# A change to a kernel

A Trainium2 kernel in raw Bass. Each change is traced through the code before it is run; then its result is given, and at the end why.

## The inputs

The reference program's inputs, by name, type and shape:

~~~text
L0_attn_x: float32 [4, 2048, 256]
L0_attn_sin: float32 [1369, 16]
L0_attn_cos: float32 [1369, 16]
L0_attn_w_qkv: float32 [256, 768]
L0_attn_b_qkv: float32 [768]
L0_attn_w_proj: float32 [256, 256]
L0_attn_b_proj: float32 [256]
L0_ffn_w_gate: float32 [704, 256]
L0_ffn_w_up: float32 [704, 256]
L0_ffn_w_down: float32 [256, 704]
~~~

## The kernel

This version passes the check below. Parts that the changes do not touch are left out, as marked.

~~~python
from contextlib import ExitStack
import concourse.bass as bass
from concourse import mybir
F32 = mybir.dt.float32
BF16 = mybir.dt.bfloat16
F32R = mybir.dt.float32r
I32 = mybir.dt.int32
ALU = mybir.AluOpType
ACT = mybir.ActivationFunctionType
AX = mybir.AxisListType
P = 128
B, N, C = 4, 2048, 256
H, DH = 16, 16
HALF = DH // 2
G = B * H
ROPE = 1369
PRE = N - ROPE
FF = 704
FH = FF // 2
BLK = 16
CT = C // P
CHUNK = 512
CHUNKS = N // CHUNK
NCH = B * CHUNKS
KT = N // P
TILES = B * KT
SCALE = 0.25
EPS = 1e-5
PARTS = 2
STACK = 3 * DH
MROWS = 3
ROWS = MROWS + STACK
SROW = 64
UNROLL = 4
FK = [(0, 128), (128, 128), (256, FH - 256)]
FULL, LESS = (0, 1, 3, 4), (2, 5)
BELOW = 1.0 + 2.0 ** -22
ROUND = 1.5 * 2.0 ** 22
EXPONENT = 0x7F800000
TILES_S = KT * CHUNKS
S_BANKS, T_BANKS, O_BANK = 3, 4, 7
W_STEPS = (0, 3, 5)
AHEAD = 20
M_AFTER = 51
VAR_STEPS = 6
LN_STEPS = 6
class Turn:
    def __init__(self, eng, i):
        self.eng, self.i, self.products = eng, i, {}
    def __mul__(self, k):
        if k not in self.products:
            self.products[k] = self.eng.snap(self.i * k)
        return self.products[k]
class At:
    def __init__(self, i, c):
        self.i, self.c, self.u = i, c, c % UNROLL
    def times(self, k, plus=0):
        return self.i * (UNROLL * k) + (self.c * k + plus)
    def back(self, steps):
        return At(self.i, self.c - steps)
    def static(self, c):
        return isinstance(self.i, int) and self.c == c
    def quad(self, k, plus=0):
        return self.i * k + (self.c // UNROLL * k + plus)
def wait_after(eng, sem, value):
    if not isinstance(value, int) or value > 0:
        eng.wait_ge(sem, value)
def run_straight(total, stages):
    for s in range(total + max(lag for lag, _ in stages)):
        for lag, fn in stages:
            if 0 <= s - lag < total:
                fn(At(0, s - lag))
def run_steps(eng, total, stages):
    longest = max(lag for lag, _ in stages)
    first = -(-(longest + UNROLL) // UNROLL) * UNROLL
    last = total // UNROLL * UNROLL
    def straight(s):
        for lag, fn in stages:
            if 0 <= s - lag < total:
                fn(At(0, s - lag))
    if last - first < UNROLL:
        first = last = total + longest
    for s in range(first):
        straight(s)
    if last > first:
        with eng.Fori(0, (last - first) // UNROLL) as register:
            i = Turn(eng, register)
            for u in range(UNROLL):
                for lag, fn in stages:
                    fn(At(i, first + u - lag))
        for s in range(last, total + longest):
            straight(s)
def t_place(g, i):
    return 1 + g * (TILES_S + 1) + i + (i > M_AFTER)
def m_place(g):
    return 0 if g == 0 else 1 + (g - 1) * (TILES_S + 1) + M_AFTER + 1
def t_bank(place):
    return S_BANKS + place % T_BANKS
def norm_group(n, alone):
    if n.u != 3:
        return None
    if alone:
        return (n.back(-8), slice(4, 8)) if isinstance(n.i, int) and n.c >= TILES - 8 else None
    return n, slice(0, 8 if n.c >= 8 else 4)
def each_head(fn):
    for g in range(G):
        fn(At(0, g))
def layer_kernel(nc, x, xT, sinT, cosT, w_qk, w_v, b_qk, b_v, w_proj, b_proj, w_gate, w_up, w_down, eye, out):
    nc.disable_value_cache = True
    ctx = ExitStack()
    with ctx:
        def sb(name, shape, dt=F32):
            return ctx.enter_context(nc.sbuf_tensor(name, shape, dt))
        def sem(name):
            return ctx.enter_context(nc.semaphore(name))
        qk_dram = nc.dram_tensor("qk_parts", (B, 4, PARTS, 2, 8, HALF, N), F32, kind="Internal").ap()
        qk_heads = qk_dram.rearrange("b (m k) j s h d t -> (b m) k j s h d t", k=2)
        att_dram = nc.dram_tensor("att", (G, DH + 1, N), F32, kind="Internal").ap()
        inv_dram = nc.dram_tensor("inverse_sums", (G, N), F32, kind="Internal").ap()
        ps = ctx.enter_context(nc.psum_tensor("ps", [P, 8, 512], F32))
# ... lines 121 to 133 left out
        qst = [sb(f"qst{i}", [SROW + STACK, N], F32R) for i in range(2)]
        kst = [sb(f"kst{i}", [SROW + STACK, N], F32R) for i in range(2)]
        v_view = v_all[:, :].rearrange("p (b h t d) -> p b h t d", b=B, h=H, t=KT)
        def carve(start=0):
            at = [start]
            def take(words, pattern=None, dt=F32, **dims):
                a = arena[:, at[0]:at[0] + words]
                at[0] += words
                assert at[0] <= arena_words
                if dt != F32:
                    a = a.bitcast(dt)
                return a.rearrange(pattern, **dims) if pattern else a
            return take
        take = carve()
# ... lines 148 to 154 left out
        wqk = take(CT * 2 * C, "p (c n) -> p c n", c=CT)
        wv = take(CT * C, "p (c n) -> p c n", c=CT)
        bqk = take(4)
        phase_a_end = arena_words - 2 * (4 * KT + 4 * KT)
        WIDTHS = (6 * C, 6 * C, 2 * FF)
        w_nat, w_am, w_sc, w_inv, w_at = [], [], [], [], B * H * KT * DH // 2
        for words in WIDTHS:
            w_nat.append(v_all[:, w_at:w_at + words])
            w_at += words
            for small in (w_am, w_sc, w_inv):
                small.append(v_all[:, w_at:w_at + words // BLK])
                w_at += words // BLK
        w_m = v_all[:, w_at:w_at + max(WIDTHS)]
        take = carve(phase_a_end)
        mx = [take(KT * 4, "p (q c) -> p q c", c=4) for _ in range(2)]
        nm = [take(KT) for _ in range(2)]
        res = [take(KT) for _ in range(2)]
        mp = [take(MROWS * KT // 2, "p (j q) -> p j q", dt=BF16, q=KT) for _ in range(2)]
        take = carve(m_rows_start)
        m_rows = [take(P)[0:MROWS * KT] for _ in range(2)]
        take = carve()
        pt = [take(N) for _ in range(2)]
        vs = [take(KT * 32, "p (t d) -> p t d", t=KT) for _ in range(2)]
        ost = [take(CHUNK) for _ in range(2)]
        sum_t = [take(KT) for _ in range(4)]
        at_r = [take(CT * P, "p (c t) -> p c t", c=CT) for _ in range(4)]
        sm_r = [take(CT * P, "p (c t) -> p c t", c=CT) for _ in range(4)]
        xr_r = [take(C) for _ in range(4)]
        y_r = [take(C) for _ in range(4)]
        x1_r = [take(C) for _ in range(4)]
        xh_r = [take(C) for _ in range(4)]
        xm_r = [take(C) for _ in range(2)]
        xhT_r = [take(C, "p (c t) -> p c t", c=CT) for _ in range(2)]
        y2_r = [take(C) for _ in range(4)]
        o_r = [take(C) for _ in range(4)]
        hT_r = [take(6 * P, "p (k t) -> p k t", k=6) for _ in range(2)]
        bn = take(48, "p (t s) -> p t s", s=6)
        std, rstd, shift, ln_t, ln_d, sums, var = (take(8) for _ in range(7))
        x_am, x_sc, x_inv = ([take(C // BLK) for _ in range(2)] for _ in range(3))
        h_am, h_sc, h_inv = ([take(FF // BLK) for _ in range(2)] for _ in range(3))
        hh_r = [v_all[:, i * FF:(i + 1) * FF] for i in range(4)]
        hm_r = [v_all[:, (4 + i) * FF:(5 + i) * FF] for i in range(2)]
        e_r = [v_all[:, (6 + i) * FF:(7 + i) * FF] for i in range(2)]
        ident_in, wa_in, tab_in, wp_in = (sem(n) for n in ("ident_in", "wa_in", "tab_in", "wp_in"))
        wffn_in = [sem(f"wffn_in{i}") for i in range(3)]
        xt_in = [sem(f"xt_in{i}") for i in range(2)]
        s_in = [sem(f"s_in{i}") for i in range(2)]
        t_in = [sem(f"t_in{i}") for i in range(2)]
        m_in = [sem(f"m_in{i}") for i in range(2)]
        sum_in = [sem(f"sum_in{i}") for i in range(4)]
        c_in = [sem(f"c_in{i}") for i in range(4)]
# ... lines 206 to 210 left out
        wt_psum, wt_out, b_const, bias_psum, bias_done = (sem(n) for n in (
            "wt_psum", "wt_out", "b_const", "bias_psum", "bias_done"))
        qk_psum, qk_out, v_psum, v_out = (sem(n) for n in ("qk_psum", "qk_out", "v_psum", "v_out"))
        rot_ready, rotsin, t1_done, qr_done, hi_done, parts_ready = (sem(n) for n in (
            "rot_ready", "rotsin", "t1_done", "qr_done", "hi_done", "parts_ready"))
        s_psum, s_done, neg_max, m_step, m_split = (sem(n) for n in ("s_psum", "s_done", "neg_max", "m_step", "m_split"))
        mt_psum, mt_out, t_psum, p_ready = (sem(n) for n in ("mt_psum", "mt_out", "t_psum", "p_ready"))
        pv_step, v_staged, o_out, inverted = (sem(n) for n in ("pv_step", "v_staged", "o_out", "inverted"))
# ... lines 219 to 228 left out
        LEFT = FF - 5 * P
        block = ctx.enter_context(nc.Block())
        @block.sync
        def _(sp):
            def load_rows(dst, src, loaded):
                sp.dma_start(dst[:, 0:5, :], src[0:5 * P, :].rearrange("(r p) c -> p r c", p=P)).then_inc(loaded, 16)
                sp.dma_start(dst[0:LEFT, 5, :], src[5 * P:FF, :]).then_inc(loaded, 16)
            def load_x(n):
                wait_after(sp, v_psum, n.times(2, -2))
                sp.dma_start(xt[n.u % 2], xT.rearrange("(c p) t -> p c t", p=P)[:, :, bass.ds(n.times(CHUNK), CHUNK)]
                             ).then_inc(xt_in[n.u % 2], 16)
# ... lines 240 to 256 left out
            def load_rows_of(row, slot, bm, h8, loaded):
                heads = qk_heads[bm]
                q_rows, k_rows = (t[:, :].bitcast(F32) for t in (qst[slot], kst[slot]))
                sp.dma_start(k_rows[row:row + DH, :], heads[1, 0, :, h8]).then_inc(loaded, 16)
                sp.dma_start(k_rows[row + DH:row + 3 * DH, :], heads[1, 0:2, :, h8]).then_inc(loaded, 16)
                sp.dma_start(q_rows[row:row + 2 * DH, :], heads[0, 0:2, :, h8]).then_inc(loaded, 16)
                sp.dma_start(q_rows[row + 2 * DH:row + 3 * DH, :], heads[0, 0, :, h8]).then_inc(loaded, 16)
            def load_s(bm, h8):
                load_rows_of(SROW, h8 % 2, bm, h8, s_in[h8 % 2])
            def load_t(bm, h8):
                load_rows_of(MROWS, h8 % 2, bm, h8, t_in[h8 % 2])
            def store_parts(n):
                sp.wait_ge(parts_ready, n.times(1, 1))
                dst = qk_dram[n.quad(1)].rearrange("m j s h d t -> j (s h d) m t")
                for j, part in enumerate((hi[n.c % 2], qx[n.c % 3])):
                    sp.dma_start(dst[j, :, :, n.u * CHUNK:(n.u + 1) * CHUNK], part).then_inc(parts_out[n.c % 2], 16)
            def load_later_x(n):
                if not n.static(0) and not n.static(1):
                    load_x(n)
            def load_first_stack(n):
                if n.static(NCH - 3):
                    for p in range(2):
                        sp.wait_ge(parts_out[p], 16 * PARTS * CHUNKS // 2)
                    load_s(0, 0)
                    load_t(0, 0)
                    load_s(0, 1)
            run_straight(NCH, [(0, load_later_x), (3, store_parts), (3, load_first_stack)])
            for p in range(2):
                sp.wait_ge(parts_out[p], 16 * PARTS * NCH // 2)
            def load_maxima(g):
                sp.wait_ge(mt_out, g + 1)
                for j in range(MROWS):
                    sp.dma_start(qst[g % 2][j:j + 1, :].bitcast(F32),
                                 m_rows[g % 2][j * KT:(j + 1) * KT, :]).then_inc(m_in[g % 2], 16)
            load_maxima(0)
            def head(bm, c):
                g = bm * 8 + c if isinstance(bm, int) else G // 2
                g1, g2, g3, bm_t, bm_s = (k if isinstance(bm, int) else sp.snap(k) for k in (
                    bm * 8 + (c - 1), bm * 8 + (c - 2), bm * 8 + (c - 3), bm + (c + 1) // 8, bm + (c + 2) // 8))
                if g < G - 1:
                    if g >= 1:
                        sp.wait_ge(t_psum, bm * (8 * TILES_S) + c * TILES_S)
                    load_t(bm_t, (c + 1) % 8)
                if g < G - 2:
                    sp.wait_ge(s_psum, bm * (8 * TILES_S) + (c + 1) * TILES_S)
                    load_s(bm_s, (c + 2) % 8)
                if 1 <= g <= G:
                    sp.wait_ge(o_out, bm * 8 + c)
                    for qb in range(CHUNKS):
                        sp.dma_start(att_dram[g1, :, qb * CHUNK:(qb + 1) * CHUNK],
                                     ost[(c - 1) % 2][32 * qb:32 * qb + DH + 1, :]).then_inc(o_store[(c - 1) % 2], 16)
                if 2 <= g <= G + 1:
                    if g >= 6:
                        sp.wait_ge(inv_out[(c - 2) % 4], bm * 32 + 16 * ((c - 6) // 4 + 1))
                    sp.wait_ge(o_store[c % 2], bm * (64 * CHUNKS) + 16 * CHUNKS * ((c - 2) // 2 + 2))
                    sp.dma_start(sum_t[(c - 2) % 4], att_dram[g2, DH, :].rearrange("(p t) -> p t", p=P)
                                 ).then_inc(sum_in[(c - 2) % 4], 16)
                if g >= 3:
                    sp.wait_ge(inverted, bm * 8 + (c - 2))
                    sp.dma_start(inv_dram[g3].rearrange("(p t) -> p t", p=P), sum_t[(c - 3) % 4]
                                 ).then_inc(inv_out[(c - 3) % 4], 16)
                if g < G - 1:
                    load_maxima(g + 1)
# ... lines 320 to 328 left out
            def load_tile(b, q, c):
                if not isinstance(q, int):
                    sp.wait_ge(y_done, b * KT + q * 4 + (c - 3))
                for ct in range(CT):
                    heads, tokens = slice(ct * 8, ct * 8 + 8), bass.ds(q * (4 * P) + c * P, P)
                    sp.dma_start(at_r[c][:, ct], att_v[b, heads, 0:DH, tokens]).then_inc(c_in[c], 16)
                    sp.dma_start(sm_r[c][:, ct], inv_v[b, heads, tokens].unsqueeze(1).broadcast_to([8, DH, P])
                                 ).then_inc(c_in[c], 16)
                sp.dma_start(xr_r[c], x[bass.ds(b * N + q * (4 * P) + c * P, P), :]).then_inc(c_in[c], 16)
# ... lines 338 to 341 left out
            for p in range(2):
                sp.wait_ge(o_store[p], 16 * CHUNKS * (G // 2 + 1))
            for p in range(4):
                sp.wait_ge(inv_out[p], 16 * G // 4)
# ... lines 346 to 353 left out
        def _(pe):
            def transpose_weights(w):
# ... lines 356 to 361 left out
                for k, (a, r) in enumerate(groups):
# ... lines 363 to 369 left out
                    else:
                        for j, (f0, nf) in enumerate(FK):
                            mm = nc.tensor.transpose(ps[0:nf, 6 + n % 2, j * P:j * P + P],
                                                     wd_n[:, r, a * FH + f0:a * FH + f0 + nf], ident[:, :])
                    mm.then_inc(wt_psum, 1)
            def weights(n):
                for w in range(3):
                    if n.static(W_STEPS[w]):
                        transpose_weights(w)
                if n.static(W_STEPS[2]):
                    pe.wait_ge(wp_in, 48)
                    pe.wait_ge(prep, 6)
                    wait_after(pe, wt_out, 12)
                    for c in range(CT):
                        mm = nc.tensor.matmul(ps[:, 6, 0:C], bv_cols[:, c], wp[:, c], start=(c == 0), stop=(c == CT - 1))
                    mm.then_inc(bias_psum, 1)
            pe.wait_ge(wa_in, 48)
            def project(n):
                p = n.u % 2
                pe.wait_ge(xt_in[p], n.quad(32, 16 * (n.u // 2 + 1)))
                for m in range(4):
                    wait_after(pe, qk_out, n.times(4, m - 3))
                    for c in range(CT):
                        mm = nc.tensor.matmul(ps[:, m, :], wqk[:, c, m * P:(m + 1) * P], xt[p][:, c],
                                              start=(c == 0), stop=(c == CT - 1))
                    mm.then_inc(qk_psum, 1)
                for v in range(2):
                    wait_after(pe, v_out, n.times(2, v - 1))
                    for t in range(2):
                        for c in range(CT):
                            mm = nc.tensor.matmul(ps[:, 4 + v, t * C:(t + 1) * C],
                                                  xt[p][:, c, (2 * v + t) * P:(2 * v + t + 1) * P], wv[:, c],
                                                  start=(c == 0), stop=(c == CT - 1))
                    mm.then_inc(v_psum, 1)
            run_straight(NCH, [(0, project), (2, weights)])
            pe.wait_ge(qk_out, 4 * NCH)
            pe.wait_ge(prep, 6)
            def s_tile(g, i):
                if i == 0:
                    pe.wait_ge(s_in[g.u % 2], g.quad(128, 64 * (g.u // 2 + 1)))
                n = g.c * TILES_S + i
                if n >= S_BANKS:
                    pe.wait_ge(s_done, n - S_BANKS + 1)
                qt, kc = i // CHUNKS, i % CHUNKS
                q, k = qst[g.u % 2], kst[g.u % 2]
                nc.tensor.matmul(ps[:, n % S_BANKS, :], q[SROW:SROW + STACK, qt * P:(qt + 1) * P],
                                      k[SROW:SROW + STACK, kc * CHUNK:(kc + 1) * CHUNK], start=True, stop=True
                                 ).then_inc(s_psum, 1)
            def t_bank_free(place):
                back = place - T_BANKS
                if back == m_place(G):
                    back -= T_BANKS
                if back < 0:
                    return
                g, i = divmod(back - 1, TILES_S + 1)
                if back == 0 or i == M_AFTER + 1:
                    pe.wait_ge(mt_out, 1 if back == 0 else g + 2)
                else:
                    pe.wait_ge(p_ready, g * TILES_S + i - (i > M_AFTER) + 1)
            def m_tile(g):
                pe.wait_ge(m_split, g + 1)
                t_bank_free(m_place(g))
                nc.tensor.transpose(ps[0:MROWS * KT, t_bank(m_place(g)), 0:P // 2].bitcast(BF16),
                                    mp[g % 2].rearrange("p j q -> p (j q)"), ident16[:, :]).then_inc(mt_psum, 1)
            def t_tile(g, kb, qb):
                i = kb * CHUNKS + qb
                if i == 0:
                    pe.wait_ge(t_in[g.u % 2], g.quad(128, 64 * (g.u // 2 + 1)))
                    pe.wait_ge(m_in[g.c % 2], 16 * MROWS * (g.c // 2 + 1))
                t_bank_free(t_place(g.c, i))
                nc.tensor.matmul(ps[:, t_bank(t_place(g.c, i)), :], kst[g.u % 2][0:ROWS, kb * P:(kb + 1) * P],
                                 qst[g.u % 2][0:ROWS, qb * CHUNK:(qb + 1) * CHUNK],
                                 start=True, stop=True).then_inc(t_psum, 1)
            def pv(g, kb):
                if kb == 0:
                    pe.wait_ge(v_staged, g.times(1, 1))
                    wait_after(pe, o_out, g.times(1))
                pe.wait_ge(p_ready, g.times(TILES_S, CHUNKS * (kb + 1)))
                for qb in range(CHUNKS):
                    mm = nc.tensor.matmul(ps[32 * qb:32 * qb + 32, O_BANK, :], vs[g.u % 2][:, kb, :],
                                          pt[kb % 2][:, qb * CHUNK:(qb + 1) * CHUNK],
                                          start=(kb == 0), stop=(kb == KT - 1))
                mm.then_inc(pv_step, 1)
            def head(g):
                nxt, after = g.back(-1), g.back(-2)
                for kb in range(KT):
                    for qb in range(CHUNKS):
                        t_tile(g, kb, qb)
                        i = kb * CHUNKS + qb + AHEAD
                        if i < TILES_S and not g.static(G - 1):
                            s_tile(nxt, i)
                        elif i >= TILES_S and not g.static(G - 1) and not g.static(G - 2):
                            s_tile(after, i - TILES_S)
                        if kb * CHUNKS + qb == M_AFTER and not g.static(G - 1):
                            m_tile(g.c + 1)
                    if kb:
                        pv(g, kb - 1)
                    elif not g.static(0):
                        pv(g.back(1), KT - 1)
            for i in range(TILES_S):
                s_tile(At(0, 0), i)
            for i in range(AHEAD):
                s_tile(At(0, 1), i)
                if i == 7:
                    m_tile(0)
            pe.wait_ge(b_const, 2)
            pe.wait_ge(v_out, 2 * NCH)
            pe.wait_ge(bias_done, 1)
            each_head(head)
            pv(At(0, G - 1), KT - 1)
            pe.wait_ge(o_out, G)
            pe.wait_ge(s_done, G * TILES_S)
            def proj(n):
                pe.wait_ge(att_n, n.times(1, 1))
                wait_after(pe, y_done, n.times(1))
                for ct in range(CT):
                    mm = nc.tensor.matmul(ps[:, 0, 0:C], at_r[n.u][:, ct], wp[:, ct], start=(ct == 0), stop=(ct == CT - 1))
                mm.then_inc(proj_psum, 1)
            def xT_tile(n):
                pe.wait_ge(xh_done, n.times(1, 1))
                wait_after(pe, xhT_out, n.times(1))
                wait_after(pe, hT_out, n.times(2, -4))
                for ct in range(CT):
                    mm = nc.tensor.transpose(ps[:, 1, C + ct * P:C + (ct + 1) * P],
                                             xh_r[n.u][:, ct * P:(ct + 1) * P], ident[:, :])
                mm.then_inc(xhT_psum, 1)
            def hT_tile(n):
                pe.wait_ge(hq_done, n.times(2, 2))
                wait_after(pe, hT_out, n.times(2))
                if not (isinstance(n.i, int) and n.c + 2 >= TILES):
                    pe.wait_ge(xhT_out, n.times(1, 3))
                for bank, tiles in ((1, LESS), (6, FULL)):
                    for j, k in enumerate(tiles):
                        f0, nf = k // 3 * FH + FK[k % 3][0], FK[k % 3][1]
                        mm = nc.tensor.transpose(ps[0:nf, bank, j * P:(j + 1) * P], hh_r[n.u][:, f0:f0 + nf], ident[:, :])
                    mm.then_inc(hT_psum, 1)
            def gate_up(n):
                pe.wait_ge(xhT_out, n.times(1, 1))
                for hf in range(2):
                    wait_after(pe, h_done, n.times(2, hf - 1))
                    for ct in range(CT):
                        for w, bank in ((wgT, 2 + 2 * hf), (wuT, 3 + 2 * hf)):
                            mm = nc.tensor.matmul(ps[:, bank, 0:FH], xhT_r[n.u % 2][:, ct], w[:, ct, hf * FH:(hf + 1) * FH],
                                                  start=(ct == 0), stop=(ct == CT - 1))
                    mm.then_inc(gu_psum, 1)
            def down(n):
                wait_after(pe, y2_done, n.times(1))
                for j, k in enumerate(LESS + FULL):
                    if j in (0, len(LESS)):
                        pe.wait_ge(hT_out, n.times(2, 1 + (j > 0)))
                    nf = FK[k % 3][1]
                    mm = nc.tensor.matmul(ps[:, 7, 0:C], hT_r[n.u % 2][0:nf, j], wdT[0:nf, k],
                                          start=(j == 0), stop=(j == 5))
                mm.then_inc(dn_psum, 1)
            run_steps(pe, TILES, [(7, xT_tile), (2, proj), (7, gate_up), (9, hT_tile), (9, down)])
        @block.scalar
        def _(act):
            def weights_out(step):
                for w in range(3):
                    if not step.static(W_STEPS[w]):
                        continue
                    for k in range(4):
# ... lines 532 to 537 left out
                        else:
# ... lines 539 to 541 left out
                            nc.scalar.activation(wdT[0:nf, 3 * hf + 2, r * P:(r + 1) * P], ps[0:nf, 6 + n % 2, 2 * P:3 * P],
                                                 ACT.Copy).then_inc(wt_out, 1)
            act.wait_ge(prep, 3)
            act.wait_ge(wa_in, 48)
            def v_out_of_psum(n):
                for v in range(2):
                    k0 = n.u * 4 + 2 * v
                    dst = v_all[:, bass.ds(n.quad(H * KT * DH), H * KT * DH)].rearrange("p (h t d) -> p t h d", h=H, t=KT)
                    nc.scalar.activation(dst[:, k0:k0 + 2], ps[:, 4 + v, :].rearrange("p (t h d) -> p t h d", t=2, h=H),
                                         ACT.Copy).then_inc(v_out, 1)
            def qk_out_of_psum(n):
                p = n.u % 2
                if n.c >= 3:
                    act.wait_ge(parts_out[(n.c - 3) % 2], 16 * PARTS * ((n.c - 3) // 2 + 1))
                for m in range(4):
                    act.wait_ge(qk_psum, n.times(4, m + 1))
                    nc.scalar.activation(qx[n.c % 3][:, m], ps[:, m, :], ACT.Identity, bias=bqk[:, m:m + 1],
                                         scale=1.0 if m % 2 else SCALE).then_inc(qk_out, 1)
                    if m == 0 and not n.static(0):
                        v_out_of_psum(n.back(1))
                act.wait_ge(qk_out, n.times(4, 4))
                wait_after(act, qr_done, n.times(1, -1))
                for a, b in ((0, 64), (64, 0)):
                    nc.scalar.activation(rot[p][a:a + 64], qx[n.c % 3][b:b + 64], ACT.Copy).then_inc(rot_ready, 1)
            run_straight(NCH, [(0, qk_out_of_psum), (2, weights_out)])
            act.wait_ge(v_psum, 2 * NCH)
            v_out_of_psum(At(0, NCH - 1))
            act.sem_inc(o_store[0], 16 * CHUNKS)
            act.sem_inc(o_store[1], 16 * CHUNKS)
            def maxima(g):
                act.wait_ge(mt_psum, g + 1)
                if g >= 2:
                    act.wait_ge(m_in[g % 2], 16 * MROWS * (g // 2))
                nc.scalar.activation(m_rows[g % 2], ps[0:MROWS * KT, t_bank(m_place(g)), 0:P // 2].bitcast(BF16), ACT.Copy
                                     ).then_inc(mt_out, 1)
            def out_of_psum(g):
                act.wait_ge(pv_step, g.times(KT, KT))
                act.wait_ge(o_store[g.u % 2], g.quad(32 * CHUNKS, 16 * CHUNKS * (g.u // 2 + 1)))
                nc.scalar.activation(ost[g.u % 2], ps[:, O_BANK, :], ACT.Copy).then_inc(o_out, 1)
            def head(g):
                for kb in range(KT):
                    wait_after(act, pv_step, g.times(KT, kb - 1))
                    for qb in range(CHUNKS):
                        i = kb * CHUNKS + qb
                        act.wait_ge(t_psum, g.times(TILES_S, i + 1))
                        nc.scalar.activation(pt[kb % 2][:, qb * CHUNK:(qb + 1) * CHUNK],
                                             ps[:, t_bank(t_place(g.c, i)), :], ACT.Exp).then_inc(p_ready, 1)
                        if not g.static(0) and kb == 1 and qb == 0:
                            out_of_psum(g.back(1))
                        if i == M_AFTER and not g.static(G - 1):
                            maxima(g.c + 1)
            maxima(0)
            each_head(head)
            out_of_psum(At(0, G - 1))
            def norm1(n):
                act.wait_ge(ln_step, n.quad(LN_STEPS, LN_STEPS))
                wait_after(act, y2_done, n.times(1, -3))
                nc.scalar.activation(x1_r[n.u], y_r[n.u], ACT.Identity, bias=shift[:, n.u:n.u + 1],
                                     scale=rstd[:, n.u:n.u + 1]).then_inc(x1_done, 1)
            def norm2(n):
                act.wait_ge(ln_step, n.quad(LN_STEPS, 3 * LN_STEPS))
                wait_after(act, out_st[n.u], n.quad(16))
                nc.scalar.activation(o_r[n.u], y2_r[n.u], ACT.Identity, bias=shift[:, 4 + n.u:5 + n.u],
                                     scale=rstd[:, 4 + n.u:5 + n.u]).then_inc(o_done, 1)
            def store_out(n):
                act.wait_ge(o_done, n.times(1, 1))
                act.dma_start(out[bass.ds(n.times(P), P), :], o_r[n.u]).then_inc(out_st[n.u], 16)
            def xT_out(n):
                act.wait_ge(xhT_psum, n.times(1, 1))
                wait_after(act, gu_psum, n.times(2, -2))
                nc.scalar.activation(xhT_r[n.u % 2], ps[:, 1, C:2 * C].rearrange("p (c t) -> p c t", c=CT),
                                     ACT.Copy).then_inc(xhT_out, 1)
            def hT_out_of_psum(n):
                wait_after(act, dn_psum, n.times(1, -1))
                nf = FK[2][1]
                act.wait_ge(hT_psum, n.times(2, 1))
                nc.scalar.activation(hT_r[n.u % 2][0:nf, 0:2], ps[0:nf, 1, 0:2 * P].rearrange("p (k t) -> p k t", k=2),
                                     ACT.Copy).then_inc(hT_out, 1)
                act.wait_ge(hT_psum, n.times(2, 2))
                nc.scalar.activation(hT_r[n.u % 2][:, 2:6], ps[:, 6, :].rearrange("p (k t) -> p k t", k=4), ACT.Copy
                                     ).then_inc(hT_out, 1)
            def silu(n):
                wait_after(act, h_done, n.times(2, -2))
                for hf in range(2):
                    act.wait_ge(gu_psum, n.times(2, hf + 1))
                    nc.scalar.activation(e_r[n.u % 2][:, hf * FH:(hf + 1) * FH], ps[:, 2 + 2 * hf, 0:FH], ACT.Silu
                                         ).then_inc(e_done, 1)
            def deviation(n, alone):
                if group := norm_group(n, alone):
                    e, cols = group
                    act.wait_ge(var_step, e.quad(VAR_STEPS, VAR_STEPS))
                    nc.scalar.activation(std[:, cols], var[:, cols], ACT.Sqrt).then_inc(std_done, 1)
            run_steps(act, TILES, [
# ... lines 635 to 639 left out
        def _(dve):
            def quantise(jobs):
                def v(a):
                    return a.rearrange("p (b e) -> p b e", e=BLK)
                def bc(a, blocks):
                    return a.unsqueeze(2).broadcast_to([P, blocks, BLK])
# ... lines 646 to 648 left out
                for j, k in order:
                    for x, xn, m, am, sc, inv, step, at, blocks in jobs[j:j + 1]:
                        if k > 1:
                            dve.wait_ge(step, at({3: 1, 4: 2}.get(k, k - 1)))
                        if k == 1:
                            ins = nc.vector.tensor_reduce(am, v(x), AX.X, ALU.max, apply_absolute_value=True)
# ... lines 655 to 666 left out
                        else:
                            ins = nc.vector.tensor_tensor(xn, xn, m, ALU.add)
                        ins.then_inc(step, 1)
            def quantise_weights(w):
                if w == 0:
                    dve.wait_ge(w_pad, 1)
                wait_after(dve, w_quant, 2 * w)
                dve.wait_ge(wffn_in[w], 32 if w < 2 else 16)
                quantise([(w_nat[w], w_nat[w], w_m[:, 0:WIDTHS[w]], w_am[w], w_sc[w], w_inv[w], w_step,
                           lambda k: 8 * w + k, WIDTHS[w] // BLK)])
# ... lines 677 to 685 left out
            dve.wait_ge(wp_in, 48)
            nc.vector.tensor_copy(bv_cols[:, :, :], bv_t.unsqueeze(2).broadcast_to([P, CT, P])).then_inc(prep, 1)
            dve.wait_ge(prep, 6)
            def times_cos(n):
                x = qx[n.c % 3]
                dve.wait_ge(rot_ready, n.times(2, 2))
                nc.vector.tensor_tensor(x, x, cos_t[:, n.u * CHUNK:(n.u + 1) * CHUNK].unsqueeze(1)
                                        .broadcast_to([P, 4, CHUNK]), ALU.mult).then_inc(t1_done, 1)
            def rope_and_high(n):
                p, x = n.u % 2, qx[n.c % 3]
                dve.wait_ge(rotsin, n.times(1, 1))
                dve.wait_ge(t1_done, n.times(1, 1))
                nc.vector.tensor_tensor(x, x, rot[p], ALU.add).then_inc(qr_done, 1)
                dve.wait_ge(qr_done, n.times(1, 1))
                if n.c >= 2:
                    dve.wait_ge(parts_out[p], 16 * PARTS * (n.c // 2))
                nc.vector.tensor_copy(hi[p].bitcast(F32R), x).then_inc(hi_done, 1)
            def later_weights(n):
                for w in (1, 2):
                    if n.static(W_STEPS[w]):
                        quantise_weights(w)
            run_straight(NCH, [(1, rope_and_high), (0, times_cos), (0, later_weights)])
            dve.wait_ge(bias_psum, 1)
            nc.vector.tensor_tensor(bp_bc[:, :], ps[:, 6, 0:C], bp_bc[:, :], ALU.add).then_inc(bias_done, 1)
            def maxima(g):
                for i in range(TILES_S):
                    n = g.c * TILES_S + i
                    dve.wait_ge(s_psum, n + 1)
                    nc.vector.tensor_reduce(mx[g.u % 2][:, i // 4, i % 4:i % 4 + 1], ps[:, n % S_BANKS, :], AX.X, ALU.max
                                            ).then_inc(s_done, 1)
                    if i == TILES_S - 1:
                        dve.wait_ge(s_done, n + 1)
                        nc.vector.tensor_reduce(nm[g.u % 2], mx[g.u % 2], AX.X, ALU.max, negate=True).then_inc(neg_max, 1)
                    if i == 47 and g.c >= 4:
                        invert_sums(g.back(4))
            def invert_sums(g):
                dve.wait_ge(sum_in[g.u], g.quad(16, 16))
                nc.vector.reciprocal(sum_t[g.u], sum_t[g.u]).then_inc(inverted, 1)
            each_head(maxima)
            for g in range(G - 4, G):
                invert_sums(At(0, g))
            dve.wait_ge(pv_step, G * KT)
            dve.wait_ge(o_out, G)
            def variance(n, alone):
                group = norm_group(n, alone)
                if not group:
                    return
                e, cols = group
                at = lambda k: e.quad(VAR_STEPS, k)
                g_bn, g_var, g_sums, g_d = bn[:, cols], var[:, cols], sums[:, cols], ln_d[:, cols]
                if cols.start == 0:
                    dve.wait_ge(y_step, e.times(1, 1))
                if cols.stop == 8:
                    dve.wait_ge(y2_step, e.back(8).times(1, 1))
                nc.vector.tensor_tensor(g_d, g_bn[:, :, 1], g_bn[:, :, 4], ALU.subtract).then_inc(var_step, 1)
                nc.vector.tensor_tensor(g_var, g_bn[:, :, 2], g_bn[:, :, 5], ALU.add).then_inc(var_step, 1)
# ... lines 742 to 749 left out
            def inverse_std(n, alone):
# ... lines 751 to 755 left out
                def link(k, ins):
                    ins.then_inc(ln_step, 1)
                    dve.wait_ge(ln_step, e.quad(LN_STEPS, k))
                dve.wait_ge(std_done, e.quad(1, 1))
                if cols.start == 0:
                    wait_after(dve, x1_done, e.times(1, -3))
                if cols.stop == 8:
                    wait_after(dve, o_done, e.back(8).times(1, -3))
                link(1, nc.vector.reciprocal(sd, sd))
                link(2, nc.vector.tensor_tensor(t, sd, sd, ALU.mult))
# ... lines 766 to 770 left out
            def residual1(n):
                dve.wait_ge(proj_psum, n.times(1, 1))
                dve.wait_ge(xb_done, n.times(1, 1))
                wait_after(dve, x1_done, n.times(1, -3))
                nc.vector.tensor_tensor(y_r[n.u], ps[:, 0, 0:C], xr_r[n.u], ALU.add).then_inc(y_done, 1)
                dve.wait_ge(y_done, n.times(1, 1))
                nc.vector.bn_stats(bn[:, n.u], y_r[n.u]).then_inc(y_step, 1)
            def residual2(n):
                dve.wait_ge(dn_psum, n.times(1, 1))
                wait_after(dve, o_done, n.times(1, -3))
                nc.vector.tensor_tensor(y2_r[n.u], ps[:, 7, 0:C], x1_r[n.u], ALU.add).then_inc(y2_done, 1)
                dve.wait_ge(y2_done, n.times(1, 1))
                nc.vector.bn_stats(bn[:, 4 + n.u], y2_r[n.u]).then_inc(y2_step, 1)
            def job_x(n):
                p = n.u % 2
                dve.wait_ge(x1_done, n.times(1, 1))
                wait_after(dve, xhT_psum, n.times(1, -3))
                wait_after(dve, xh_done, n.times(1, -1))
                return (x1_r[n.u], xh_r[n.u], xm_r[p], x_am[p], x_sc[p], x_inv[p], xq_step, lambda k: n.times(8, k), C // BLK)
            def job_h(n):
                p = n.u % 2
                wait_after(dve, hq_done, n.times(2, -2))
                dve.wait_ge(h_done, n.times(2, 2))
                return (hh_r[n.u], hh_r[n.u], hm_r[p], h_am[p], h_sc[p], h_inv[p], hq_step, lambda k: n.times(8, k), FF // BLK)
            def quantise_xh(n):
                quantise([job_x(n)] + ([job_h(n.back(2))] if n.c >= 2 else []))
            def quantise_last_h(n):
                if n.static(TILES - 2) or n.static(TILES - 1):
                    quantise([job_h(n)])
            def silu_up(n):
                wait_after(dve, hT_psum, n.times(2, -6))
                for hf in range(2):
                    cols = slice(hf * FH, (hf + 1) * FH)
                    dve.wait_ge(e_done, n.times(2, hf + 1))
                    nc.vector.tensor_tensor(hh_r[n.u][:, cols], ps[:, 3 + 2 * hf, 0:FH], e_r[n.u % 2][:, cols],
                                            ALU.mult).then_inc(h_done, 1)
# ... lines 807 to 811 left out
        def _(pool):
            nc.gpsimd.memset(wg_n[LEFT:P, 5, :], 0.0)
            nc.gpsimd.memset(wu_n[LEFT:P, 5, :], 0.0).then_inc(w_pad, 1)
            def round_weights(w):
                pool.wait_ge(w_step, 8 * w + 8)
                v, sc = w_nat[w].rearrange("p (b e) -> p b e", e=BLK), w_sc[w].unsqueeze(2)
                nc.gpsimd.tensor_tensor(w_nat[w], w_nat[w], w_m[:, 0:WIDTHS[w]], ALU.subtract).then_inc(w_quant, 1)
                pool.wait_ge(w_quant, 2 * w + 1)
                nc.gpsimd.tensor_tensor(v, v, sc.broadcast_to([P, WIDTHS[w] // BLK, BLK]), ALU.mult).then_inc(w_quant, 1)
            round_weights(0)
            pool.wait_ge(prep, 4)
            def times_sin(n):
                p = n.u % 2
                pool.wait_ge(rot_ready, n.times(2, 2))
                nc.gpsimd.tensor_tensor(rot[p], rot[p], sin_t[:, n.u * CHUNK:(n.u + 1) * CHUNK].unsqueeze(1)
                                        .broadcast_to([P, 4, CHUNK]), ALU.mult).then_inc(rotsin, 1)
            def low_part(n):
                x = qx[n.c % 3]
                pool.wait_ge(hi_done, n.times(1, 1))
                nc.gpsimd.tensor_tensor(x, x, hi[n.u % 2], ALU.subtract).then_inc(parts_ready, 1)
            def later_weights(n):
                for w in (1, 2):
                    if n.static(W_STEPS[w]):
                        round_weights(w)
            run_straight(NCH, [(0, times_sin), (1, low_part), (0, later_weights)])
            pool.wait_ge(parts_ready, NCH)
            for p in range(2):
                pool.wait_ge(parts_out[p], 16 * PARTS * NCH // 2)
            for s in range(2):
                mm = nc.gpsimd.memset(kst[s][0:MROWS, :].bitcast(F32), 1.0)
            mm.then_inc(b_const, 1)
            pool.wait_ge(b_const, 1)
            nc.gpsimd.memset(ones[:, :], 1.0)
            for p in range(2):
                nc.gpsimd.memset(vs[p][:, :, DH + 1:], 0.0)
                mm = nc.gpsimd.memset(vs[p][:, :, DH:DH + 1], 1.0)
            mm.then_inc(b_const, 1)
            pool.wait_ge(v_out, 2 * NCH)
            pool.wait_ge(b_const, 2)
            def stage_v(g):
                nc.gpsimd.tensor_copy(vs[g.u % 2][:, :, 0:DH], v_all[:, bass.ds(g.times(KT * DH), KT * DH)]
                                      .rearrange("p (t d) -> p t d", t=KT)).then_inc(v_staged, 1)
            def split_maxima(g):
                p, first = g.u % 2, 3 * g.c
# ... lines 856 to 864 left out
            each_head(split_maxima)
            pool.wait_ge(bias_done, 1)
            pool.wait_ge(pv_step, G * KT)
            def normalise(n):
                pool.wait_ge(c_in[n.u], n.quad(80, 80))
                nc.gpsimd.tensor_tensor(at_r[n.u], at_r[n.u], sm_r[n.u], ALU.mult).then_inc(att_n, 1)
                nc.gpsimd.tensor_tensor(xr_r[n.u], xr_r[n.u], bp_bc[:, :], ALU.add).then_inc(xb_done, 1)
            def rounded(t, m, sc, step, at, done, blocks):
                v = t.rearrange("p (b e) -> p b e", e=BLK)
                nc.gpsimd.tensor_tensor(t, t, m, ALU.subtract).then_inc(step, 1)
                pool.wait_ge(step, at)
                nc.gpsimd.tensor_tensor(v, v, sc.unsqueeze(2).broadcast_to([P, blocks, BLK]), ALU.mult).then_inc(done, 1)
            def round_x(n):
                pool.wait_ge(xq_step, n.times(8, 8))
                rounded(xh_r[n.u], xm_r[n.u % 2], x_sc[n.u % 2], xr_step, n.times(1, 1), xh_done, C // BLK)
            def round_h(n):
                p, nb = n.u % 2, FH // BLK
                for hf in range(2):
                    cols = slice(hf * FH, (hf + 1) * FH)
                    pool.wait_ge(hq_step, n.times(8, 8))
                    rounded(hh_r[n.u][:, cols], hm_r[p][:, cols], h_sc[p][:, hf * nb:(hf + 1) * nb], hr_step,
                            n.times(2, hf + 1), hq_done, nb)
            run_steps(pool, TILES, [(1, normalise), (6, round_x), (8, round_h)])
def kernel(**inputs):
# ... lines 889 to 893 left out
    def halves_first(t):
        rows = t.shape[0]
        return t.reshape(rows, 2, 2, 8, 2, HALF).transpose(0, 2, 1, 4, 3, 5).reshape(rows, 2 * C)
# ... lines 897 to 914 left out
    args = [nc.dram_tensor(f"in_{k}", v.shape, mybir.dt.from_np(v.dtype), kind="ExternalInput").ap()
            for k, v in arrays.items()]
    out = nc.dram_tensor("out", (B * N, C), F32, kind="ExternalOutput").ap()
# ... lines 918 to 921 left out
~~~

## The check

Each version is built for the chip and then run in the instruction-level simulator with its race detector on. The run must end, and the outputs must be finite and agree with the reference within bounds. A version can fail by a data race, a semaphore race, a deadlock, NaN or inf, wrong values, a read of memory that it has not written, or a refusal by the build. The simulator fills memory that was never written with NaN and refuses most reads of bytes that still belong to an earlier tile. The race detector takes semaphore waits and drains, with what follows from them, as order. Queue order serves between TensorE's matmuls and transposes, except in the row-tile case below; on another engine it does not order a compute instruction's write after an earlier compute instruction's read, whatever the distance. It also counts as data races, when nothing orders them, two engines on one PSUM bank and 32-partition quadrant, reads included; two matmuls from different row tiles of one tiling mode into one bank and quadrant; and two Pool instructions in which different Q7 cores both read or both write the same 16 partitions, the cores being counted from each operand's start partition. A wait on an engine's compute instruction covers its earlier compute instructions. Most reads of SBUF or PSUM bytes last written under another tensor's name are refused, padding included.

## Change 1, to the kernel above

~~~diff
--- before.py
+++ after.py
@@ -38,10 +38,13 @@
 ROUND = 1.5 * 2.0 ** 22
 EXPONENT = 0x7F800000
 TILES_S = KT * CHUNKS
-S_BANKS, T_BANKS, O_BANK = 3, 4, 7
+BANKS, O_BANK = 7, 7
 W_STEPS = (0, 3, 5)
 AHEAD = 20
 M_AFTER = 51
+ORDER = "TSTSTTSSTSV" "STTSTSTV" "TSSTSTSV" "STTSTSVST"
+assert [ORDER.count(_c) for _c in "STV"] == [16, 16, 4]
+PT_BUFS = 4
 VAR_STEPS = 6
 LN_STEPS = 6
 class Turn:
@@ -90,12 +93,27 @@
                     fn(At(i, first + u - lag))
         for s in range(last, total + longest):
             straight(s)
-def t_place(g, i):
-    return 1 + g * (TILES_S + 1) + i + (i > M_AFTER)
-def m_place(g):
-    return 0 if g == 0 else 1 + (g - 1) * (TILES_S + 1) + M_AFTER + 1
-def t_bank(place):
-    return S_BANKS + place % T_BANKS
+def bank_turns():
+    turns = []
+    for n in range(TILES_S + AHEAD):
+        turns.append(("s", n))
+        if n == TILES_S + 7:
+            turns.append(("m", 0))
+    s, t = TILES_S + AHEAD, 0
+    for step in ORDER * (G * KT // 4):
+        if step == "S" and s < G * TILES_S:
+            turns.append(("s", s))
+            s += 1
+        elif step == "T":
+            turns.append(("t", t))
+            if t % TILES_S == M_AFTER and t // TILES_S < G - 1:
+                turns.append(("m", t // TILES_S + 1))
+            t += 1
+    return turns
+TURNS = bank_turns()
+PLACE = {tile: place for place, tile in enumerate(TURNS)}
+def bank_of(kind, n):
+    return PLACE[kind, n] % BANKS
 def norm_group(n, alone):
     if n.u != 3:
         return None
@@ -173,13 +191,16 @@
         take = carve(m_rows_start)
         m_rows = [take(P)[0:MROWS * KT] for _ in range(2)]
         take = carve()
-        pt = [take(N) for _ in range(2)]
         vs = [take(KT * 32, "p (t d) -> p t d", t=KT) for _ in range(2)]
         ost = [take(CHUNK) for _ in range(2)]
         sum_t = [take(KT) for _ in range(4)]
         at_r = [take(CT * P, "p (c t) -> p c t", c=CT) for _ in range(4)]
         sm_r = [take(CT * P, "p (c t) -> p c t", c=CT) for _ in range(4)]
         xr_r = [take(C) for _ in range(4)]
+        late_start = 2 * KT * 32 + 2 * CHUNK + 4 * KT + 8 * CT * P + 4 * C
+        take = carve(late_start)
+        pt = [take(N) for _ in range(PT_BUFS)]
+        take = carve(late_start)
         y_r = [take(C) for _ in range(4)]
         x1_r = [take(C) for _ in range(4)]
         xh_r = [take(C) for _ in range(4)]
@@ -404,79 +425,74 @@
             run_straight(NCH, [(0, project), (2, weights)])
             pe.wait_ge(qk_out, 4 * NCH)
             pe.wait_ge(prep, 6)
-            def s_tile(g, i):
+            def bank_free(kind, n):
+                place = PLACE[kind, n]
+                if place < BANKS:
+                    return
+                before, k = TURNS[place - BANKS]
+                if before == "s":
+                    pe.wait_ge(s_done, k + 1)
+                elif before == "t":
+                    pe.wait_ge(p_ready, k + 1)
+                else:
+                    pe.wait_ge(mt_out, k + 1)
+            def s_tile(n):
+                g, i = n // TILES_S, n % TILES_S
                 if i == 0:
-                    pe.wait_ge(s_in[g.u % 2], g.quad(128, 64 * (g.u // 2 + 1)))
-                n = g.c * TILES_S + i
-                if n >= S_BANKS:
-                    pe.wait_ge(s_done, n - S_BANKS + 1)
+                    pe.wait_ge(s_in[g % 2], 64 * (g // 2 + 1))
+                bank_free("s", n)
                 qt, kc = i // CHUNKS, i % CHUNKS
-                q, k = qst[g.u % 2], kst[g.u % 2]
-                nc.tensor.matmul(ps[:, n % S_BANKS, :], q[SROW:SROW + STACK, qt * P:(qt + 1) * P],
-                                      k[SROW:SROW + STACK, kc * CHUNK:(kc + 1) * CHUNK], start=True, stop=True
+                nc.tensor.matmul(ps[:, bank_of("s", n), :], qst[g % 2][SROW:SROW + STACK, qt * P:(qt + 1) * P],
+                                 kst[g % 2][SROW:SROW + STACK, kc * CHUNK:(kc + 1) * CHUNK], start=True, stop=True
                                  ).then_inc(s_psum, 1)
-            def t_bank_free(place):
-                back = place - T_BANKS
-                if back == m_place(G):
-                    back -= T_BANKS
-                if back < 0:
-                    return
-                g, i = divmod(back - 1, TILES_S + 1)
-                if back == 0 or i == M_AFTER + 1:
-                    pe.wait_ge(mt_out, 1 if back == 0 else g + 2)
-                else:
-                    pe.wait_ge(p_ready, g * TILES_S + i - (i > M_AFTER) + 1)
             def m_tile(g):
                 pe.wait_ge(m_split, g + 1)
-                t_bank_free(m_place(g))
-                nc.tensor.transpose(ps[0:MROWS * KT, t_bank(m_place(g)), 0:P // 2].bitcast(BF16),
+                bank_free("m", g)
+                nc.tensor.transpose(ps[0:MROWS * KT, bank_of("m", g), 0:P // 2].bitcast(BF16),
                                     mp[g % 2].rearrange("p j q -> p (j q)"), ident16[:, :]).then_inc(mt_psum, 1)
-            def t_tile(g, kb, qb):
-                i = kb * CHUNKS + qb
-                if i == 0:
-                    pe.wait_ge(t_in[g.u % 2], g.quad(128, 64 * (g.u // 2 + 1)))
-                    pe.wait_ge(m_in[g.c % 2], 16 * MROWS * (g.c // 2 + 1))
-                t_bank_free(t_place(g.c, i))
-                nc.tensor.matmul(ps[:, t_bank(t_place(g.c, i)), :], kst[g.u % 2][0:ROWS, kb * P:(kb + 1) * P],
-                                 qst[g.u % 2][0:ROWS, qb * CHUNK:(qb + 1) * CHUNK],
+            def t_tile(n):
+                g, kb, qb = n // TILES_S, n % TILES_S // CHUNKS, n % CHUNKS
+                if n % TILES_S == 0:
+                    pe.wait_ge(t_in[g % 2], 64 * (g // 2 + 1))
+                    pe.wait_ge(m_in[g % 2], 16 * MROWS * (g // 2 + 1))
+                bank_free("t", n)
+                nc.tensor.matmul(ps[:, bank_of("t", n), :], kst[g % 2][0:ROWS, kb * P:(kb + 1) * P],
+                                 qst[g % 2][0:ROWS, qb * CHUNK:(qb + 1) * CHUNK],
                                  start=True, stop=True).then_inc(t_psum, 1)
-            def pv(g, kb):
+            def pv(n):
+                g, kb = n // KT, n % KT
                 if kb == 0:
-                    pe.wait_ge(v_staged, g.times(1, 1))
-                    wait_after(pe, o_out, g.times(1))
-                pe.wait_ge(p_ready, g.times(TILES_S, CHUNKS * (kb + 1)))
+                    pe.wait_ge(v_staged, g + 1)
+                    if g:
+                        pe.wait_ge(o_out, g)
+                pe.wait_ge(p_ready, CHUNKS * (n + 1))
                 for qb in range(CHUNKS):
-                    mm = nc.tensor.matmul(ps[32 * qb:32 * qb + 32, O_BANK, :], vs[g.u % 2][:, kb, :],
-                                          pt[kb % 2][:, qb * CHUNK:(qb + 1) * CHUNK],
+                    mm = nc.tensor.matmul(ps[32 * qb:32 * qb + 32, O_BANK, :], vs[g % 2][:, kb, :],
+                                          pt[n % PT_BUFS][:, qb * CHUNK:(qb + 1) * CHUNK],
                                           start=(kb == 0), stop=(kb == KT - 1))
                 mm.then_inc(pv_step, 1)
-            def head(g):
-                nxt, after = g.back(-1), g.back(-2)
-                for kb in range(KT):
-                    for qb in range(CHUNKS):
-                        t_tile(g, kb, qb)
-                        i = kb * CHUNKS + qb + AHEAD
-                        if i < TILES_S and not g.static(G - 1):
-                            s_tile(nxt, i)
-                        elif i >= TILES_S and not g.static(G - 1) and not g.static(G - 2):
-                            s_tile(after, i - TILES_S)
-                        if kb * CHUNKS + qb == M_AFTER and not g.static(G - 1):
-                            m_tile(g.c + 1)
-                    if kb:
-                        pv(g, kb - 1)
-                    elif not g.static(0):
-                        pv(g.back(1), KT - 1)
-            for i in range(TILES_S):
-                s_tile(At(0, 0), i)
-            for i in range(AHEAD):
-                s_tile(At(0, 1), i)
-                if i == 7:
+            pe.wait_ge(v_out, 2 * NCH)
+            pe.wait_ge(bias_done, 1)
+            for n in range(TILES_S + AHEAD):
+                s_tile(n)
+                if n == TILES_S + 7:
                     m_tile(0)
             pe.wait_ge(b_const, 2)
-            pe.wait_ge(v_out, 2 * NCH)
-            pe.wait_ge(bias_done, 1)
-            each_head(head)
-            pv(At(0, G - 1), KT - 1)
+            s, t, v = TILES_S + AHEAD, 0, -1
+            for step in ORDER * (G * KT // 4):
+                if step == "T":
+                    t_tile(t)
+                    if t % TILES_S == M_AFTER and t // TILES_S < G - 1:
+                        m_tile(t // TILES_S + 1)
+                    t += 1
+                elif step == "V":
+                    if v >= 0:
+                        pv(v)
+                    v += 1
+                elif s < G * TILES_S:
+                    s_tile(s)
+                    s += 1
+            pv(v)
             pe.wait_ge(o_out, G)
             pe.wait_ge(s_done, G * TILES_S)
             def proj(n):
@@ -572,7 +588,7 @@
                 act.wait_ge(mt_psum, g + 1)
                 if g >= 2:
                     act.wait_ge(m_in[g % 2], 16 * MROWS * (g // 2))
-                nc.scalar.activation(m_rows[g % 2], ps[0:MROWS * KT, t_bank(m_place(g)), 0:P // 2].bitcast(BF16), ACT.Copy
+                nc.scalar.activation(m_rows[g % 2], ps[0:MROWS * KT, bank_of("m", g), 0:P // 2].bitcast(BF16), ACT.Copy
                                      ).then_inc(mt_out, 1)
             def out_of_psum(g):
                 act.wait_ge(pv_step, g.times(KT, KT))
@@ -580,13 +596,14 @@
                 nc.scalar.activation(ost[g.u % 2], ps[:, O_BANK, :], ACT.Copy).then_inc(o_out, 1)
             def head(g):
                 for kb in range(KT):
-                    wait_after(act, pv_step, g.times(KT, kb - 1))
+                    wait_after(act, pv_step, g.c * KT + kb - (PT_BUFS - 1))
                     for qb in range(CHUNKS):
                         i = kb * CHUNKS + qb
-                        act.wait_ge(t_psum, g.times(TILES_S, i + 1))
-                        nc.scalar.activation(pt[kb % 2][:, qb * CHUNK:(qb + 1) * CHUNK],
-                                             ps[:, t_bank(t_place(g.c, i)), :], ACT.Exp).then_inc(p_ready, 1)
-                        if not g.static(0) and kb == 1 and qb == 0:
+                        n = g.c * TILES_S + i
+                        act.wait_ge(t_psum, n + 1)
+                        nc.scalar.activation(pt[(g.c * KT + kb) % PT_BUFS][:, qb * CHUNK:(qb + 1) * CHUNK],
+                                             ps[:, bank_of("t", n), :], ACT.Exp).then_inc(p_ready, 1)
+                        if i == 6 and g.c:
                             out_of_psum(g.back(1))
                         if i == M_AFTER and not g.static(G - 1):
                             maxima(g.c + 1)
@@ -711,7 +728,7 @@
                 for i in range(TILES_S):
                     n = g.c * TILES_S + i
                     dve.wait_ge(s_psum, n + 1)
-                    nc.vector.tensor_reduce(mx[g.u % 2][:, i // 4, i % 4:i % 4 + 1], ps[:, n % S_BANKS, :], AX.X, ALU.max
+                    nc.vector.tensor_reduce(mx[g.u % 2][:, i // 4, i % 4:i % 4 + 1], ps[:, bank_of("s", n), :], AX.X, ALU.max
                                             ).then_inc(s_done, 1)
                     if i == TILES_S - 1:
                         dve.wait_ge(s_done, n + 1)
~~~

### Trace

1. Hunks in order.
- Constants: `BANKS, O_BANK = 7, 7`, `ORDER`, its assert, `PT_BUFS = 4`.
- `bank_turns`, `PLACE`, `bank_of`: S, T and m tiles share one ring over PSUM banks 0 to 6.
- Arena: four `pt` at `late_start`, aliasing `y_r` onward; `vs`, `ost`, `sum_t`, `at_r`, `sm_r`, `xr_r` move down 4096 words.
- PE: `bank_free`, integer tile indices, a loop over `ORDER`; the `v_out` and `bias_done` waits move ahead of the first S tile.
- ACT `maxima`: bank from `bank_of`.
- ACT `head`: `pv_step` wait with lag 3, `pt` slot mod 4, `out_of_psum` at `i == 6`.
- DVE `maxima`: bank from `bank_of`.

2. Does the assert hold? The four strings give (S, T, V) = (5,5,1), (3,4,1), (4,3,1), (4,4,1), total 16, 16, 4. Over 256 repeats that is 4096 T and 1024 V; S runs from 84 and stops at 4096. `v` starts at -1, the loop ends with `pv(1022)`, and the trailing `pv(v)` is `pv(1023)`. The PE loop and `bank_turns` apply the same tests, so issue order equals `TURNS`.

3. First use of each bank, where `place < BANKS` returns without a wait. Banks 0 to 3: `pe.wait_ge(qk_out, 4 * NCH)`. Banks 4 and 5: the moved `pe.wait_ge(v_out, 2 * NCH)`. Bank 6: `wait_after(pe, wt_out, 12)` earlier, and the moved `pe.wait_ge(bias_done, 1)` for the DVE read. Can the moved waits hang? ACT raises `v_out` to 32 after `v_psum` 32, and DVE raises `bias_done` before its `maxima`; neither needs an S tile.

4. Row tiles in one bank. S operands start at partition 64 and T operands at 0. The Trainium skill, "PSUM — Partial Sum Buffer", states that different row tiles may not use one bank together and that software must synchronise them. Is that done?
- The prologue has 85 places, with m0 at 72. S78 is place 79 and waits `mt_out` 1.
- T0 is place 85, bank 1; place 78 is S77, so it waits `s_done` 78. That reduce followed `dve.wait_ge(s_psum, 78)`.
- Places 86 to 94 are S84, T1, S85, T2, T3, S86, S87, T4, S88. S87 at place 92 is bank 1 again and waits `p_ready` 1. That exp followed `act.wait_ge(t_psum, 1)`.
- The last of 8256 places is T4095, bank 8255 mod 7 = 2, waiting `p_ready` 4089.

Every matmul is chained through the reader of the bank's previous tile. The same chain separates an ACT read from a DVE read of one bank. All tiles use `start=True`, so no stale sum is added.

5. The `pt` ring. Block n writes `pt[n % 4]`, last read by `pv(n - 4)`, whose last matmul raises `pv_step` to n - 3. ACT waits for `g.c * KT + kb - 3`: nothing for n = 0 to 3, 1 for n = 4, 1020 for n = 1023. The same page states that matmuls complete in program order, so the increment on the last one covers all four. `pv(n)` waits `p_ready` 4(n + 1), exactly block n's exps.

6. Can PE and ACT block each other? Within a repeat, the V steps come after 5, 9, 12 and 15 T tiles and run `pv` -1, 0, 1, 2, which need 0, 4, 8 and 12 exps; all those T tiles are already issued. Exp block n needs `pv(n - 4)`, issued at V number n - 3, after at most 4(n - 3) + 5 T tiles. PE's bank waits before that point reach only blocks up to n - 2, so no cycle forms.

7. Bank 7. `out_of_psum(g - 1)` follows exp 6 of head g and waits `pv_step` 16g; `pv(16g - 1)` is issued after T4 of the head. `pv(16g)` comes after T8 and waits `o_out` g. T5 and T6 wait only on tiles seven places back, so exp 6 runs. In head 63, with no S tiles left, T8 waits on the exp of T1, which precedes the copy. `pv_step` and `o_out` keep one incrementing source each, and `pv_step`, `o_out` and `o_store` keep their former totals.

8. m tiles and SP. `m_tile(g + 1)` follows T51 and needs `m_split` g + 2, hence all S tiles of head g + 1. For g = 0, S127 is issued before T48, where s = 132. ACT runs `maxima(g.c + 1)` directly after exp 51, matching `TURNS`. S still leads T by about 84, so SP's waits on `t_psum` 64g, `s_psum` 64(g + 1), `o_out` g and `inverted` g - 2 are met before PE needs `load_s(g + 2)` near T44. The reuse of `mx[g % 2]` at S tile 64(g + 2) follows `pe.wait_ge(m_split, g + 1)`. The call of `stage_v` and its waits lie in the left-out part of `split_maxima`.

9. Space. `late_start` = 1024 + 1024 + 64 + 2048 + 1024 = 5184, equal to the sum of the takes before it. `pt` ends at 5184 + 8192 = 13376. The former carve ended at 4096 + 5184 + 8144 = 17424 minus nothing, under the same assert; the exact sum is 17424, so `arena_words` exceeds 13376. `phase_a_end` is `arena_words` - 256, at least 17168, which leaves `mx`, `nm`, `res` and `mp` above `pt`. `m_rows_start` is defined in left-out lines.

10. Correction to step 9: 4096 + 5184 + 8144 is 17424, and the late takes add to 3072 + 512 + 512 + 2048 + 1536 + 48 + 56 + 96 + 264 = 8144, so the bound stands as computed.

11. `pt` against phase A data. The first exp follows T0, which follows `qk_out` 64, `v_out` 32, `bias_done` and `b_const` 2; Pool raised the last after both `parts_out` waits. All printed phase A readers of the arena are finished by then.

12. Late buffers against `pt`. DVE has `dve.wait_ge(pv_step, G * KT)` before writing `y_r`, `bn` or `xh_r`. Pool has `pool.wait_ge(pv_step, G * KT)`. ACT's `out_of_psum(At(0, G - 1))` waits `pv_step` 1024 before `x1_r`, `xhT_r`, `hT_r` and `o_r`. SP's `load_tile` writes only words 2112 to 5184, below `pt`. All views belong to the tensor `arena`, so no name changes.

13. The moved `vs`, words 0 to 1024. Pool's memsets follow `parts_ready` 16 and both `parts_out` waits, which descend from `qk_psum` 64 and cover all PE work before chunk 15's V matmuls. Those matmuls read `xt[1]` and `wv`; the offsets of the first phase A takes are left out.

14. Entry to the last phase. PE waits `p_ready` 4096 in `pv(1023)`, then `o_out` 64 and `s_done` 4096, covering every reader of banks 0 to 7, m tiles included through ACT's later instructions.

15. Weighing. No printed line yields a race, a cycle, an overflow or a changed value; the arithmetic is untouched. The riskiest new access is an S matmul entering a bank last written by a T matmul of another row tile, closed by `pe.wait_ge(p_ready, k + 1)` in `bank_free`, with `pe.wait_ge(s_done, k + 1)` for the reverse. The remaining doubt is the unseen placement of `m_rows` and of the buffer under `vs`. The version is expected to pass.

Verdict before the run: it passes the check (chance of passing: 83 in 100).

### Result

The version passed the check. It also gave the right result on a Trainium2 chip.

## Why change 1 passed

A near version failed with a data race:

~~~text
PsumBankConflict: PSUM bank conflict (core 0): PE WRITE(ps) and the earlier Activation READ(ps) both use PSUM bank 4, partitions 0-31, and nothing orders them: the earlier instruction is Activation instruction #143 and engine PE is only synchronized with Activation instructions through #140.
Prior Instruction I-25836 : ACT Activation wait:S[v_psum]>=32 out=[dt.float32@v_all_set+12480:[[16384, 128], [16, 2], [256, 16], [1, 16]]] in=[dt.float32@ps_set+2048:[[4096, 128], [1, 512]], 0, 1, 0] func=ActivationFunctionType.Copy  update:S[v_out]++1
[cut]
~~~

From that version to this one:

~~~diff
--- before.py
+++ after.py
@@ -472,4 +472,6 @@
                                           start=(kb == 0), stop=(kb == KT - 1))
                 mm.then_inc(pv_step, 1)
+            pe.wait_ge(v_out, 2 * NCH)
+            pe.wait_ge(bias_done, 1)
             for n in range(TILES_S + AHEAD):
                 s_tile(n)
@@ -477,6 +479,4 @@
                     m_tile(0)
             pe.wait_ge(b_const, 2)
-            pe.wait_ge(v_out, 2 * NCH)
-            pe.wait_ge(bias_done, 1)
             s, t, v = TILES_S + AHEAD, 0, -1
             for step in ORDER * (G * KT // 4):
~~~

The easiest place to break was the first entry of S tiles into the shared ring. `bank_free` returns without a wait while `place < BANKS`, so S tiles 0 to 6 enter banks 0 to 6 unguarded by it. The starting kernel kept its early S tiles in banks 0 to 2, covered by `pe.wait_ge(qk_out, 4 * NCH)`, so the `v_out` and `bias_done` waits could stand after the prologue. Now S tile 4 lands in bank 4, which the ScalarE copy in `v_out_of_psum` reads, and S tile 6 in bank 6, which the VectorE add into `bp_bc` reads.

The rule comes from the Trainium skill, "PSUM — Partial Sum Buffer": two engines on one bank and quadrant must be kept apart by a semaphore. `pe.wait_ge(v_out, 2 * NCH)` and `pe.wait_ge(bias_done, 1)` ahead of the first `s_tile` do that.

The near version left both waits after the prologue. Its message names a PE write to bank 4 against I-25836, the copy with `wait:S[v_psum]>=32` reading `ps_set+2048`, which is 4 × 512. The printed part does not name the write; in the code, S tile 4 is the next PE write to bank 4 after the matmuls that raise `v_psum` to 32. The printed message does not show the same conflict on banks 5 and 6, and no chip result is given for the near version.

The trace in hindsight. Step 3 decided it, naming the moved `v_out` and `bias_done` waits for banks 4 to 6. Both bounds of step 6 hold: for n = 4, `pv(0)` follows 9 T tiles, which equals 4(n - 3) + 5, and the bank waits before it reach only T4, in block 1. Steps 8, 9, 11 and 13 rested on left-out lines: `stage_v`'s waits, `m_rows_start`, and the first phase A takes under the moved `vs`. The simulator pass and the right result on the chip settle those doubts for this run.

To carry over. When a change widens the ring of PSUM banks that a phase uses, list each bank's last reader in the previous phase. Check that the wait on that reader stands before the first matmul into the bank, since the ring's own wait skips the first lap.
